# A change to a kernel

A Trainium2 kernel in Tile for eight cores. Each change is traced through the code before it is run; then its result is given, and at the end why.

## The reference

~~~python
import numpy as np
import jax
import jax.numpy as jnp
def _softmax(x, axis=-1):
    return jax.nn.softmax(x, axis=axis)
def _gelu(x):
    return jax.nn.gelu(x, approximate=True)
def _silu(x):
    return jax.nn.silu(x)
def _sigmoid(x):
    return jax.nn.sigmoid(x)
def _layernorm(x, axis=-1, eps=1e-05):
    m = jnp.mean(x, axis=axis, keepdims=True)
    v = jnp.var(x, axis=axis, keepdims=True)
    return (x - m) / jnp.sqrt(v + eps)
def _scatter_add(tgt, idx, src, axis=0):
    return tgt.at[idx].add(src)
def _segment_sum(src, seg, n):
    return jax.ops.segment_sum(src, seg, n)
kernel_name = 'mk_xattn_seq_d1_seqx_r2_1ab7d9'
def setup_float32(seed: int=0):
    np.random.seed(seed)
    _w = jnp.asarray
    def _rec_inputs():
        import jax
        import jax.numpy as jnp
        _rk = jax.random.key(0)
        x = -0.000125 + 0.9999 * jax.random.normal(jax.random.fold_in(_rk, 1), (4, 1024, 1024), jnp.float32)
        _lenS = 1024 - jax.random.randint(jax.random.fold_in(_rk, 7), (4,), 0, max(1, 1024 // 4) + 1, jnp.int32)
        _lenS2 = 2048 - jax.random.randint(jax.random.fold_in(_rk, 8), (4,), 0, max(1, 2048 // 4) + 1, jnp.int32)
        _ctx_1024P = jax.random.normal(jax.random.fold_in(_rk, 11), (4, 16, 512), jnp.float32)
        _ctx_1024c = jax.random.dirichlet(jax.random.fold_in(_rk, 511), 0.3 * jnp.ones((16,), jnp.float32), (4, 2048))
        _ctx_1024t = jnp.einsum('bsk,bkd->bsd', _ctx_1024c, _ctx_1024P)
        _ctx_1024t = _ctx_1024t * jax.lax.rsqrt(jnp.mean(jnp.square(_ctx_1024t)) + 1e-12) * 0.953939
        ctx_1024 = 4.13588e-05 + 0.999923 * (_ctx_1024t + 0.3 * jax.random.normal(jax.random.fold_in(_rk, 611), (4, 2048, 512), jnp.float32))
        return (x, ctx_1024)
    x, ctx_1024 = _rec_inputs()
    def _L0_xattn_setup():
        import jax, jax.numpy as jnp
        import numpy as np
        EPS = 1e-06
        def _rmsnorm(x, w):
            var = jnp.mean(jnp.square(x), axis=-1, keepdims=True)
            return x * jax.lax.rsqrt(var + EPS) * w
        key = jax.random.key(0)
        ks = jax.random.split(key, 6)
        B, N, M = (4, 2048, 1024)
        d_model, memory_dim = (1024, 512)
        hidden_states = jax.random.normal(ks[0], (B, N, d_model), dtype=jnp.float32)
        memory = jax.random.normal(ks[1], (B, M, memory_dim), dtype=jnp.float32)
        W_mem = jax.random.normal(ks[2], (d_model, memory_dim), dtype=jnp.float32) / np.sqrt(memory_dim)
        W_gate = jax.random.normal(ks[3], (d_model, 2 * d_model), dtype=jnp.float32) / np.sqrt(2 * d_model)
        b_gate = jax.random.normal(ks[4], (d_model,), dtype=jnp.float32) * 0.01
        norm_w = jnp.ones((d_model,), dtype=jnp.float32)
        return {'hidden_states': hidden_states, 'memory': memory, 'W_mem': W_mem, 'W_gate': W_gate, 'b_gate': b_gate, 'norm_w': norm_w}
    _L0_xattn_all = _L0_xattn_setup()
    _L0_xattn_in = {k: v for k, v in _L0_xattn_all.items() if k in ('W_mem', 'W_gate', 'b_gate', 'norm_w')}
    del _L0_xattn_all
    return {'x': x, 'ctx_1024': ctx_1024, 'L0_xattn_W_mem': _L0_xattn_in['W_mem'], 'L0_xattn_W_gate': _L0_xattn_in['W_gate'], 'L0_xattn_b_gate': _L0_xattn_in['b_gate'], 'L0_xattn_norm_w': _L0_xattn_in['norm_w']}
def reference_float32(x, ctx_1024, L0_xattn_W_mem, L0_xattn_W_gate, L0_xattn_b_gate, L0_xattn_norm_w):
    import jax
    import jax.numpy as jnp
    def _L0_xattn_ref(hidden_states, memory, W_mem, W_gate, b_gate, norm_w):
        import jax, jax.numpy as jnp
        import numpy as np
        EPS = 1e-06
        def _rmsnorm(x, w):
            var = jnp.mean(jnp.square(x), axis=-1, keepdims=True)
            return x * jax.lax.rsqrt(var + EPS) * w
        D = hidden_states.shape[-1]
        memory_proj = jnp.einsum('bme,de->bmd', memory, W_mem)
        scores = jnp.einsum('bnd,bmd->bnm', hidden_states, memory_proj) / jnp.sqrt(jnp.float32(D))
        attn = jax.nn.softmax(scores, axis=-1)
        memory_context = jnp.einsum('bnm,bmd->bnd', attn, memory_proj)
        gate_input = jnp.concatenate([hidden_states, memory_context], axis=-1)
        gate = jax.nn.sigmoid(jnp.einsum('bnf,df->bnd', gate_input, W_gate) + b_gate)
        fused = hidden_states + gate * memory_context
        return _rmsnorm(fused, norm_w)
    x = _L0_xattn_ref(x, ctx_1024, L0_xattn_W_mem, L0_xattn_W_gate, L0_xattn_b_gate, L0_xattn_norm_w)
    return x
_drawn_inputs = setup_float32
def setup_float32(seed=0):
    import zlib
    import numpy as np
    out = dict(_drawn_inputs(seed))
    spreads = {'L0_xattn_norm_w': (1.0, 0.2)}
    factors = {'L0_xattn_b_gate': 50.71}
    for name, (base, spread) in spreads.items():
        noise = np.random.default_rng([zlib.crc32(name.encode()), seed]).standard_normal(out[name].shape)
        drawn = base * np.exp(spread * noise) if base else spread * noise
        out[name] = jnp.asarray(drawn.astype(out[name].dtype))
    for name, factor in factors.items():
        out[name] = (out[name] * factor).astype(out[name].dtype)
    return out
def setup_inputs():
    return {k: jnp.asarray(v).astype(jnp.bfloat16) for k, v in setup_float32(0).items()}
def reference(**inputs):
    out = reference_float32(**{k: v.astype(jnp.float32) for k, v in inputs.items()})
    return jax.tree.map(lambda v: v.astype(jnp.bfloat16), out)
~~~

## The kernel

This version passes the check below.

~~~python
import contextlib
import itertools
import concourse.bass as bass
from concourse import mybir
from concourse.libnrt import PhysicalAddress, get_dma_mask_from_physical, logical_to_physical_core_id
BF = mybir.dt.bfloat16
F32 = mybir.dt.float32
ACT = mybir.ActivationFunctionType
ALU = mybir.AluOpType
AX = mybir.AxisListType
ENG = mybir.EngineType
def input_shard_spec():
    return {
        "x": (("core_a", "core_b"), "hbm", None),
        "ctx_1024": (("core_a", "core_b"), None, None),
    }
def kernel(tc, ins, outs):
    nc = tc.nc
    x, ctx = ins["x"], ins["ctx_1024"]
    wm, wg = ins["L0_xattn_W_mem"], ins["L0_xattn_W_gate"]
    bg, nw = ins["L0_xattn_b_gate"], ins["L0_xattn_norm_w"]
    out = outs[0]
    groups = [list(range(8))]
    with contextlib.ExitStack() as es:
        es.enter_context(nc.allow_non_contiguous_dma(reason="row broadcast"))
        big = es.enter_context(tc.tile_pool(name="big", bufs=1))
        work = es.enter_context(tc.tile_pool(name="work", bufs=2))
        small = es.enter_context(tc.tile_pool(name="small", bufs=4))
        ps = es.enter_context(tc.tile_pool(name="ps", bufs=3, space=bass.MemoryType.PSUM))
        es.enter_context(tc.manual_schedule(engines={ENG.PE, ENG.SP, ENG.Pool, ENG.DVE, ENG.Activation}))
        warm = big.tile([128, 512], BF, name="warm")
        nc.vector.memset(warm[:], 0.0)
        wps = ps.tile([128, 512], F32, name="wps", tag="t", bufs=2)
        for i in range(7):
            nc.tensor.matmul(wps[:], lhsT=warm[:, :128], rhs=warm[:], start=True, stop=True)
        mhalf = big.tile([128, 1], F32, name="mhalf")
        nc.gpsimd.memset(mhalf[:], -0.5)
        Wm = big.tile([128, 8, 512], BF, name="Wm")
        XT = big.tile([128, 8, 512], BF, name="XT")
        cT = big.tile([128, 4, 2048], BF, name="cT", tag="A")
        cN = big.tile([128, 16, 512], BF, name="cN")
        WmT = big.tile([128, 4, 1024], BF, name="WmT")
        WgT = big.tile([128, 8, 1024], BF, name="WgT")
        WsT = big.tile([128, 8, 128], BF, name="WsT")
        xN = big.tile([128, 4, 1024], BF, name="xN")
        nwb = big.tile([128, 1024], BF, name="nwb")
        bgb = big.tile([128, 1024], BF, name="bgb")
        Gm = big.tile([128, 4, 128], BF, name="Gm")
        GT = big.tile([128, 8, 4, 128], BF, name="GT")
        QT = big.tile([128, 4, 512], BF, name="QT")
        Pall = big.tile([128, 4, 2048], BF, name="Pall", tag="B")
        P = [Pall[:, i, :] for i in range(4)]
        PT = [big.tile([128, 16, 256], BF, name=f"PT{i}") for i in range(2)]
        CT = [big.tile([128, 4, 256], BF, name=f"CT{i}") for i in range(2)]
        wmr = wm.rearrange("(k p) e -> p k e", p=128)
        for a, b in ((0, 1), (1, 2), (2, 4), (4, 6), (6, 8)):
            nc.scalar.dma_start(out=Wm[:, a:b, :], in_=wmr[:, a:b, :])
            nc.sync.dma_start_transpose(out=XT[:, a:b, :], in_=x[0, :, 128 * a:128 * b])
        for c in range(4):
            nc.sync.dma_start_transpose(out=cT[:, :, 512 * c:512 * c + 512], in_=ctx[0, 512 * c:512 * c + 512, :])
        cr = ctx[0].rearrange("(t p) e -> p t e", p=128)
        for i in range(2):
            nc.sync.dma_start(out=cN[:, 8 * i:8 * i + 8, :], in_=cr[:, 8 * i:8 * i + 8, :])
        pid = nc.sync.partition_id()
        nc.sync.dma_start_transpose(out=WsT[:], in_=wg[bass.ds(pid * 128, 128), 1024:2048])
        outv = out[:, :, :].flatten().rearrange("(r q p d) -> q p r d", r=8, q=4, p=128)
        qps = [ps.tile([128, 512], F32, name=f"q{e}", tag="s" if e < 3 else "g", bufs=3) for e in range(4)]
        for k in range(8):
            for e in range(4):
                nc.tensor.matmul(qps[e][:], lhsT=Wm[:, k, 128 * e:128 * e + 128], rhs=XT[:, k, :],
                                 start=(k == 0), stop=(k == 7))
        for e in range(4):
            if e % 2:
                nc.scalar.activation(out=QT[:, e, :], in_=qps[e][:], func=ACT.Copy, scale=1.0 / 32)
            else:
                nc.vector.tensor_scalar(out=QT[:, e, :], in0=qps[e][:], scalar1=1.0 / 32, scalar2=None, op0=ALU.mult)
        nm = [small.tile([128, 4], F32, name=f"nm{i}", bufs=1) for i in range(4)]
        sm = [small.tile([128, 4], F32, name=f"sm{i}", bufs=1) for i in range(4)]
        fac = [small.tile([128, 4], F32, name=f"fac{i}", bufs=1) for i in range(4)]
        turn = itertools.count()
        def scores(qt, c):
            s = ps.tile([128, 512], F32, name="s", tag="sg"[next(turn) % 2], bufs=3)
            for e in range(4):
                nc.tensor.matmul(s[:], lhsT=QT[:, e, 128 * qt:128 * qt + 128], rhs=cT[:, e, 512 * c:512 * c + 512],
                                 start=(e == 0), stop=(e == 3))
            nc.vector.tensor_reduce(out=nm[qt][:, c:c + 1], in_=s[:], axis=AX.X, op=ALU.max, negate=True)
            if c == 3:
                gm = small.tile([128, 1], F32, name="gm")
                nc.vector.tensor_reduce(out=gm[:], in_=nm[qt][:], axis=AX.X, op=ALU.min)
                nc.scalar.activation(out=fac[qt][:], in_=nm[qt][:], func=ACT.Exp, bias=gm[:], scale=-1.0)
            nc.scalar.activation(out=P[qt][:, 512 * c:512 * c + 512], in_=s[:], func=ACT.Exp,
                                 bias=nm[qt][:, c:c + 1], scale=1.0, accum_out=sm[qt][:, c:c + 1])
        def row_factor(qt):
            tt = small.tile([128, 4], F32, name="tt")
            nc.vector.tensor_tensor(out=tt[:], in0=fac[qt][:], in1=sm[qt][:], op=ALU.mult)
            tot = small.tile([128, 1], F32, name="tot")
            nc.vector.tensor_reduce(out=tot[:], in_=tt[:], axis=AX.X, op=ALU.add)
            rec = small.tile([128, 1], F32, name="rec")
            nc.vector.reciprocal(rec[:], tot[:])
            nc.vector.tensor_scalar(out=fac[qt][:], in0=fac[qt][:], scalar1=rec[:], scalar2=None, op0=ALU.mult)
            p = P[qt]
            for c in (0, 1, 2):
                sl = slice(512 * c, 512 * c + 512)
                nc.vector.tensor_scalar(out=p[:, sl], in0=p[:, sl], scalar1=fac[qt][:, c:c + 1], scalar2=None, op0=ALU.mult)
            nc.scalar.activation(out=p[:, 1536:2048], in_=p[:, 1536:2048], func=ACT.Copy, scale=fac[qt][:, 3:4])
        def transpose_p(qt):
            nc.sync.dma_start_transpose(out=PT[qt // 2][:, :, (qt % 2) * 128:(qt % 2) * 128 + 128], in_=P[qt])
        def load_wgt(a, b):
            nc.sync.dma_start_transpose(out=WgT[:, :, a:b], in_=wg[a:b, 0:1024])
        def context(h):
            for eb in range(4):
                cp = ps.tile([128, 256], F32, name="cp", tag="t", bufs=2)
                for m in range(16):
                    nc.tensor.matmul(cp[:], lhsT=cN[:, m, 128 * eb:128 * eb + 128], rhs=PT[h][:, m, :],
                                     start=(m == 0), stop=(m == 15))
                if eb % 2:
                    nc.scalar.copy(out=CT[h][:, eb, :], in_=cp[:])
                else:
                    nc.vector.tensor_copy(out=CT[h][:, eb, :], in_=cp[:])
        for qt, c in ((0, 0), (1, 0), (0, 1), (1, 1), (0, 2), (0, 3), (1, 2)):
            scores(qt, c)
        row_factor(0)
        transpose_p(0)
        scores(1, 3)
        scores(2, 0)
        row_factor(1)
        transpose_p(1)
        nc.sync.dma_start_transpose(out=WmT[:], in_=wm[:, :])
        for qt, c in ((2, 1), (2, 2), (2, 3), (3, 0)):
            scores(qt, c)
        row_factor(2)
        transpose_p(2)
        load_wgt(0, 256)
        for c in (1, 2, 3):
            scores(3, c)
        row_factor(3)
        transpose_p(3)
        load_wgt(256, 512)
        load_wgt(512, 1024)
        nc.sync.dma_start(out=nwb[:], in_=nw[None, :].to_broadcast([128, 1024]))
        nc.sync.dma_start(out=bgb[:], in_=bg[None, :].to_broadcast([128, 1024]))
        gp = ps.tile([128, 4, 128], F32, name="gp", tag="g", bufs=3)
        for e in range(4):
            for k in range(8):
                nc.tensor.matmul(gp[:, e, :], lhsT=Wm[:, k, 128 * e:128 * e + 128], rhs=WsT[:, k, :],
                                 start=(k == 0), stop=(k == 7))
        nc.vector.tensor_copy(out=Gm[:], in_=gp[:])
        context(0)
        O = [big.tile([128, 8, 1024], BF, name=f"O{i}", tag=t) for i, t in enumerate(["A", "B", "C", "D"])]
        with tc.collective(replica_groups=groups, shared_outs=[GT[:]] + [o[:] for o in O], sems=29) as cc:
            inc = cc.remote_dma_broadcast_einops(GT[:], Gm[:], remote_sem=cc.sems[0], repeat="R p e f -> S p R e f")
            cc.wait_inc(cc.sems[0], inc, acquire=[GT[:]])
            nc.gpsimd.dma_start(out=xN[:], in_=x[0].rearrange("(t p) e -> p t e", p=128))
            context(1)
            senders = (1, 3, 5, 4, 7, 2, 6)
            def mm_x(qt, sl, lg):
                for k in range(8):
                    nc.tensor.matmul(lg[:], lhsT=XT[:, k, 128 * qt:128 * qt + 128], rhs=WgT[:, k, sl],
                                     start=(k == 0), stop=False)
            def mm_c(qt, sl, lg):
                h, o = qt // 2, (qt % 2) * 128
                for eb in range(4):
                    nc.tensor.matmul(lg[:], lhsT=CT[h][:, eb, o:o + 128], rhs=GT[:, sl.start // 128:sl.stop // 128, eb, :],
                                     start=False, stop=(eb == 3))
            def mm_m(qt, sl, mc):
                h, o = qt // 2, (qt % 2) * 128
                for eb in range(4):
                    nc.tensor.matmul(mc[:], lhsT=CT[h][:, eb, o:o + 128], rhs=WmT[:, eb, sl],
                                     start=(eb == 0), stop=(eb == 3))
            def gates(qt, splits):
                n = len(splits)
                g = work.tile([128, 1024], F32, name="g")
                ss = small.tile([128, n], F32, name="ss")
                v = small.tile([128, 1], F32, name="v")
                pre = small.tile([128, 1], F32, name="pre")
                sls = [slice(sum(splits[:i]), sum(splits[:i + 1])) for i in range(n)]
                lgs, mcs, th, u, f = {}, {}, {}, {}, {}
                def psum(i):
                    lgs[i] = ps.tile([128, splits[i]], F32, name="lg", tag="s", bufs=3)
                    mcs[i] = ps.tile([128, splits[i]], F32, name="mc", tag="g", bufs=3)
                def front(i):
                    lb = work.tile([128, splits[i]], F32, name="lb")
                    nc.vector.tensor_tensor(out=lb[:], in0=lgs[i][:], in1=bgb[:, sls[i]], op=ALU.add)
                    th[i] = work.tile([128, splits[i]], F32, name="th")
                    nc.scalar.activation(out=th[i][:], in_=lb[:], func=ACT.Tanh, scale=0.5)
                def mix(i):
                    u[i] = work.tile([128, splits[i]], F32, name="u")
                    nc.vector.scalar_tensor_tensor(out=u[i][:], in0=th[i][:], scalar=1.0, in1=mcs[i][:], op0=ALU.add, op1=ALU.mult)
                def residual(i):
                    f[i] = work.tile([128, splits[i]], F32, name="f")
                    nc.vector.scalar_tensor_tensor(out=f[i][:], in0=u[i][:], scalar=0.5, in1=xN[:, qt, sls[i]], op0=ALU.mult, op1=ALU.add)
                def square(i):
                    sq = work.tile([128, splits[i]], BF, name="sq")
                    nc.scalar.activation(out=sq[:], in_=f[i][:], func=ACT.Square, scale=1.0 / 32, accum_out=ss[:, i:i + 1])
                    (nc.vector if i == n - 1 else nc.gpsimd).tensor_tensor(out=g[:, sls[i]], in0=f[i][:], in1=nwb[:, sls[i]], op=ALU.mult)
                def presum(i):
                    if i == 0:
                        nc.vector.tensor_scalar(out=pre[:], in0=ss[:, 0:1], scalar1=1e-6, scalar2=None, op0=ALU.add)
                    else:
                        nc.vector.tensor_tensor(out=pre[:], in0=pre[:], in1=ss[:, i:i + 1], op=ALU.add)
                for i in range(n):
                    psum(i)
                    mm_x(qt, sls[i], lgs[i])
                    if qt or i:
                        mm_c(qt, sls[i], lgs[i])
                        mm_m(qt, sls[i], mcs[i])
                    else:
                        mm_m(qt, sls[i], mcs[i])
                        mm_c(qt, sls[i], lgs[i])
                front(0)
                mix(0)
                residual(0)
                square(0)
                front(1)
                mix(1)
                presum(0)
                if n == 3:
                    front(2)
                    residual(1)
                    square(1)
                    mix(2)
                    residual(2)
                    square(2)
                    presum(1)
                else:
                    residual(1)
                    square(1)
                nc.vector.scalar_tensor_tensor(out=v[:], in0=ss[:, n - 1:n], scalar=1.0, in1=pre[:], op0=ALU.mult, op1=ALU.add)
                rs = small.tile([128, 1], F32, name="rs")
                nc.gpsimd.tensor_tensor(out=rs[:], in0=v[:], in1=mhalf[:], op=ALU.pow)
                y = work.tile([128, 1024], BF, name="y")
                nc.vector.tensor_scalar(out=y[:, 0:640], in0=g[:, 0:640], scalar1=rs[:], scalar2=None, op0=ALU.mult)
                nc.scalar.activation(out=y[:, 640:1024], in_=g[:, 640:1024], func=ACT.Copy, scale=rs[:])
                sem = cc.sems[1 + 7 * qt:8 + 7 * qt]
                for arm in tc.SwitchCoreId([ENG.Pool], n=256):
                    rank = arm.logical % 8
                    ph = logical_to_physical_core_id(arm.logical - rank, arm.node_id_4, trn_type="TRN2")
                    pa = PhysicalAddress.from_phys(ph)
                    if rank:
                        cc.remote_dma(O[qt][:, rank, :], y[:], remote_sem=sem[rank - 1], pid=pa.pnc, routing_id=pa.rid,
                                      dma_engine_mask=get_dma_mask_from_physical(arm.pa.phys, ph))
                    else:
                        for r in senders:
                            mask = get_dma_mask_from_physical(
                                logical_to_physical_core_id(arm.logical + r, arm.node_id_4, trn_type="TRN2"), ph)
                            cc.wait_inc(sem[r - 1], mask.bit_count(), acquire=[O[qt][:, r, :]])
                nc.sync.dma_start(out=outv[qt][:, 0, :], in_=y[:], cond=(pid == 0))
                for r in senders:
                    nc.sync.dma_start(out=outv[qt][:, r, :], in_=O[qt][:, r, :], cond=(pid == 0))
            for qt in range(3):
                gates(qt, [512, 512])
            gates(3, [512, 384, 128])
~~~

## The check

Each version is built for the chip and then run in the instruction-level simulator with its race detector on. The run must end, and the outputs must be finite and agree with the reference within bounds. A version can fail by a data race, a semaphore race, a deadlock, NaN or inf, wrong values, a read of memory that it has not written, or a refusal by the build. The simulator fills memory that was never written with NaN and refuses most reads of bytes that still belong to an earlier tile. Tile gives a tile its slot at its first write; tiles of one tag take their slots in the order in which the code first writes them, while other ready work may be reordered; a deadlock over slots is found when the kernel is built. The race detector takes semaphore waits and drains, with what follows from them, as order. Queue order serves between TensorE's matmuls and transposes, except in the row-tile case below; on another engine it does not order a compute instruction's write after an earlier compute instruction's read, whatever the distance. It also counts as data races, when nothing orders them, two engines on one PSUM bank and 32-partition quadrant, reads included; two matmuls from different row tiles of one tiling mode into one bank and quadrant; and two Pool instructions in which different Q7 cores both read or both write the same 16 partitions, the cores being counted from each operand's start partition. A wait on an engine's compute instruction covers its earlier compute instructions. Most reads of SBUF or PSUM bytes last written under another tensor's name are refused, padding included.

## Change 1, to the kernel above

~~~diff
--- before.py
+++ after.py
@@ -35,6 +35,8 @@
             nc.tensor.matmul(wps[:], lhsT=warm[:, :128], rhs=warm[:], start=True, stop=True)
         mhalf = big.tile([128, 1], F32, name="mhalf")
         nc.gpsimd.memset(mhalf[:], -0.5)
+        one = big.tile([1, 128], BF, name="one")
+        nc.gpsimd.memset(one[:], 1.0)
         Wm = big.tile([128, 8, 512], BF, name="Wm")
         XT = big.tile([128, 8, 512], BF, name="XT")
         cT = big.tile([128, 4, 2048], BF, name="cT", tag="A")
@@ -146,13 +148,25 @@
                                  start=(k == 0), stop=(k == 7))
         nc.vector.tensor_copy(out=Gm[:], in_=gp[:])
         context(0)
-        O = [big.tile([128, 8, 1024], BF, name=f"O{i}", tag=t) for i, t in enumerate(["A", "B", "C", "D"])]
-        with tc.collective(replica_groups=groups, shared_outs=[GT[:]] + [o[:] for o in O], sems=29) as cc:
+        O = [big.tile([128, 8, 1024 if i < 3 else 1026], BF, name=f"O{i}", tag=t) for i, t in enumerate(["A", "B", "C", "D"])]
+        GH = big.tile([128, 4, 512], BF, name="GH")
+        nc.gpsimd.memset(GH[:], 0.0)
+        nc.gpsimd.memset(O[3][:], 0.0)
+        apid = nc.scalar.partition_id()
+        with tc.collective(replica_groups=groups, shared_outs=[GT[:], GH[:]] + [o[:] for o in O], sems=33) as cc:
             inc = cc.remote_dma_broadcast_einops(GT[:], Gm[:], remote_sem=cc.sems[0], repeat="R p e f -> S p R e f")
             cc.wait_inc(cc.sems[0], inc, acquire=[GT[:]])
             nc.gpsimd.dma_start(out=xN[:], in_=x[0].rearrange("(t p) e -> p t e", p=128))
             context(1)
-            senders = (1, 3, 5, 4, 7, 2, 6)
+            senders = (1, 2, 4, 5, 6, 3, 7)
+            early = (2, 6, 3, 7)
+            def arms():
+                for arm in tc.SwitchCoreId([ENG.Pool], n=256):
+                    rank = arm.logical % 8
+                    phys = [logical_to_physical_core_id(arm.logical - rank + r, arm.node_id_4, trn_type="TRN2") for r in range(8)]
+                    pa = PhysicalAddress.from_phys(phys[0])
+                    masks = [get_dma_mask_from_physical(p, phys[0]) if r else 0 for r, p in enumerate(phys)]
+                    yield rank, dict(pid=pa.pnc, routing_id=pa.rid, dma_engine_mask=masks[rank]), masks
             def mm_x(qt, sl, lg):
                 for k in range(8):
                     nc.tensor.matmul(lg[:], lhsT=XT[:, k, 128 * qt:128 * qt + 128], rhs=WgT[:, k, sl],
@@ -169,9 +183,10 @@
                                      start=(eb == 0), stop=(eb == 3))
             def gates(qt, splits):
                 n = len(splits)
+                last = n == 3
                 g = work.tile([128, 1024], F32, name="g")
+                gh = work.tile([128, 512], BF, name="gh", bufs=1)
                 ss = small.tile([128, n], F32, name="ss")
-                v = small.tile([128, 1], F32, name="v")
                 pre = small.tile([128, 1], F32, name="pre")
                 sls = [slice(sum(splits[:i]), sum(splits[:i + 1])) for i in range(n)]
                 lgs, mcs, th, u, f = {}, {}, {}, {}, {}
@@ -179,6 +194,10 @@
                     lgs[i] = ps.tile([128, splits[i]], F32, name="lg", tag="s", bufs=3)
                     mcs[i] = ps.tile([128, splits[i]], F32, name="mc", tag="g", bufs=3)
                 def front(i):
+                    if i == 2:
+                        th[i] = work.tile([128, splits[i]], F32, name="th")
+                        nc.scalar.activation(out=th[i][:], in_=lgs[i][:], func=ACT.Tanh, scale=0.5)
+                        return
                     lb = work.tile([128, splits[i]], F32, name="lb")
                     nc.vector.tensor_tensor(out=lb[:], in0=lgs[i][:], in1=bgb[:, sls[i]], op=ALU.add)
                     th[i] = work.tile([128, splits[i]], F32, name="th")
@@ -192,7 +211,8 @@
                 def square(i):
                     sq = work.tile([128, splits[i]], BF, name="sq")
                     nc.scalar.activation(out=sq[:], in_=f[i][:], func=ACT.Square, scale=1.0 / 32, accum_out=ss[:, i:i + 1])
-                    (nc.vector if i == n - 1 else nc.gpsimd).tensor_tensor(out=g[:, sls[i]], in0=f[i][:], in1=nwb[:, sls[i]], op=ALU.mult)
+                    dst = gh[:] if last and i == 0 else g[:, sls[i]]
+                    (nc.vector if i == n - 1 else nc.gpsimd).tensor_tensor(out=dst, in0=f[i][:], in1=nwb[:, sls[i]], op=ALU.mult)
                 def presum(i):
                     if i == 0:
                         nc.vector.tensor_scalar(out=pre[:], in0=ss[:, 0:1], scalar1=1e-6, scalar2=None, op0=ALU.add)
@@ -201,6 +221,8 @@
                 for i in range(n):
                     psum(i)
                     mm_x(qt, sls[i], lgs[i])
+                    if i == 2:
+                        nc.tensor.matmul(lgs[i][:], lhsT=one[:], rhs=bgb[0:1, sls[i]], start=False, stop=False)
                     if qt or i:
                         mm_c(qt, sls[i], lgs[i])
                         mm_m(qt, sls[i], mcs[i])
@@ -211,6 +233,13 @@
                 mix(0)
                 residual(0)
                 square(0)
+                if last:
+                    for rank, kw, masks in arms():
+                        if rank in early:
+                            cc.remote_dma(GH[:, early.index(rank), :], gh[:], remote_sem=cc.sems[29 + early.index(rank)], **kw)
+                        if rank == 0:
+                            for i, r in enumerate(early):
+                                cc.wait_inc(cc.sems[29 + i], masks[r].bit_count(), acquire=[GH[:, i, :]])
                 front(1)
                 mix(1)
                 presum(0)
@@ -225,28 +254,39 @@
                 else:
                     residual(1)
                     square(1)
-                nc.vector.scalar_tensor_tensor(out=v[:], in0=ss[:, n - 1:n], scalar=1.0, in1=pre[:], op0=ALU.mult, op1=ALU.add)
-                rs = small.tile([128, 1], F32, name="rs")
-                nc.gpsimd.tensor_tensor(out=rs[:], in0=v[:], in1=mhalf[:], op=ALU.pow)
-                y = work.tile([128, 1024], BF, name="y")
-                nc.vector.tensor_scalar(out=y[:, 0:640], in0=g[:, 0:640], scalar1=rs[:], scalar2=None, op0=ALU.mult)
-                nc.scalar.activation(out=y[:, 640:1024], in_=g[:, 640:1024], func=ACT.Copy, scale=rs[:])
+                y = work.tile([128, 1026], BF, name="y")
+                rs = y[:, 1024:1026].bitcast(F32)
+                nc.vector.tensor_tensor(out=pre[:], in0=ss[:, n - 1:n], in1=pre[:], op=ALU.add)
+                nc.gpsimd.tensor_tensor(out=rs, in0=pre[:], in1=mhalf[:], op=ALU.pow)
+                if last:
+                    nc.vector.tensor_scalar(out=y[:, 0:512], in0=gh[:], scalar1=rs, scalar2=None, op0=ALU.mult)
+                    nc.vector.tensor_scalar(out=y[:, 512:768], in0=g[:, 512:768], scalar1=rs, scalar2=None, op0=ALU.mult)
+                    nc.scalar.activation(out=y[:, 768:1024], in_=g[:, 768:1024], func=ACT.Copy, scale=rs)
+                else:
+                    nc.vector.tensor_scalar(out=y[:, 0:640], in0=g[:, 0:640], scalar1=rs, scalar2=None, op0=ALU.mult)
+                    nc.scalar.activation(out=y[:, 640:1024], in_=g[:, 640:1024], func=ACT.Copy, scale=rs)
                 sem = cc.sems[1 + 7 * qt:8 + 7 * qt]
-                for arm in tc.SwitchCoreId([ENG.Pool], n=256):
-                    rank = arm.logical % 8
-                    ph = logical_to_physical_core_id(arm.logical - rank, arm.node_id_4, trn_type="TRN2")
-                    pa = PhysicalAddress.from_phys(ph)
-                    if rank:
-                        cc.remote_dma(O[qt][:, rank, :], y[:], remote_sem=sem[rank - 1], pid=pa.pnc, routing_id=pa.rid,
-                                      dma_engine_mask=get_dma_mask_from_physical(arm.pa.phys, ph))
+                for rank, kw, masks in arms():
+                    if rank and last and rank in early:
+                        cc.remote_dma(O[qt][:, rank, 512:1026], y[:, 512:1026], remote_sem=sem[rank - 1], **kw)
+                    elif rank:
+                        cc.remote_dma(O[qt][:, rank, 0:1024], y[:, 0:1024], remote_sem=sem[rank - 1], **kw)
                     else:
                         for r in senders:
-                            mask = get_dma_mask_from_physical(
-                                logical_to_physical_core_id(arm.logical + r, arm.node_id_4, trn_type="TRN2"), ph)
-                            cc.wait_inc(sem[r - 1], mask.bit_count(), acquire=[O[qt][:, r, :]])
-                nc.sync.dma_start(out=outv[qt][:, 0, :], in_=y[:], cond=(pid == 0))
-                for r in senders:
-                    nc.sync.dma_start(out=outv[qt][:, r, :], in_=O[qt][:, r, :], cond=(pid == 0))
+                            part = slice(512, 1026) if last and r in early else slice(0, 1024)
+                            cc.wait_inc(sem[r - 1], masks[r].bit_count(), acquire=[O[qt][:, r, part]])
+                if last:
+                    nc.scalar.dma_start(out=outv[qt][:, 0, :], in_=y[:, 0:1024], cond=(apid == 0))
+                    for r in senders:
+                        if r in early:
+                            nc.vector.tensor_scalar(out=O[qt][:, r, 0:512], in0=GH[:, early.index(r), :],
+                                                    scalar1=O[qt][:, r, 1024:1026].bitcast(F32), scalar2=None, op0=ALU.mult)
+                            nc.sync.dma_start(out=outv[qt][:, r, :], in_=O[qt][:, r, 0:1024], cond=(pid == 0))
+                        else:
+                            nc.scalar.dma_start(out=outv[qt][:, r, :], in_=O[qt][:, r, 0:1024], cond=(apid == 0))
+                else:
+                    for r in (0,) + senders:
+                        nc.sync.dma_start(out=outv[qt][:, r, :], in_=O[qt][:, r, 0:1024] if r else y[:, 0:1024], cond=(pid == 0))
             for qt in range(3):
                 gates(qt, [512, 512])
             gates(3, [512, 384, 128])
~~~

### Trace

1. Hunks in order.
 - `one` [1,128] BF in `big`, filled with 1.0 by Pool.
 - `O[3]` widened to 1026 columns (tag D); new `GH` [128,4,512]; Pool memsets of `GH` and `O[3]`; `apid` on Activation; `GH` added to `shared_outs`; `sems=33`.
 - New sender order, `early = (2, 6, 3, 7)`, generator `arms()`.
 - `last`, `gh` (bufs=1); `v` removed.
 - `front(2)` reads PSUM directly; a K=1 bias matmul goes into `lgs[2]`.
 - `square(0)` of the last call writes `gh`.
 - New early switch sends `gh` into `GH`, semaphores 29 to 32.
 - `y` widened to 1026, `rs` becomes a bitcast view of its last two columns, `pre` replaces `v`.
 - Late sends become partial for early ranks; final stores are split between SP and Activation, with a Vector rescale into `O[3]`.

2. Space, bytes per partition with 32-byte padding. `big`: warm 1024, mhalf 32, one 256, Wm 8192, XT 8192, A 16384, cN 16384, WmT 8192, WgT 16384, WsT 2048, xN 8192, nwb 2048, bgb 2048, Gm 1024, GT 8192, QT 4096, B 16384, PT 16384, CT 4096, C 16384, D 16416, GH 4096: 176448. `work`: g 8192, gh 1024, lb, th, u, f at 4096 each, sq 2048, y 2×2080 = 4160: 31808. `small`: twelve statistics tiles 384, gm/tt/tot/rec 512, ss and pre 256: 1152. The total is 209408. The Trainium skill (SBUF) gives about 208 KiB usable, so about 3,400 remain. It fits unless something unprinted takes more.

3. `one` and the bias matmul. `lhsT=one[:]` is [1,128] and `rhs=bgb[0:1, 896:1024]` is [1,128], both BF at partition 0; the output is [128,128], every row receiving the bias. It sits after `mm_x` (start at k=0, `stop=False`) and before `mm_c` (stop at eb=3), so has_written stays set and it adds. Is K=1 a row-tile conflict in the bank? At most it occupies the row group at 0, a mode of its own beside full-height matmuls; there are no two different row tiles of one mode. The PSUM page says writes land in issue order. `one` is memset and `bgb` DMA-filled long before. Closed.

4. `front(2)` then computes Tanh(0.5·lg) on Activation from PSUM. Its slot is a bank of its own under tag "s", and the readers follow the stopping matmul. `lb` now has two writers in the last call. `th[2]` reuses the slot of `th[0]`, last read by `mix(0)`, which is earlier in Vector order. `f[2]` needs the release of `f[0]`, read by `square(0)` on Activation and Pool; Pool does that product before the early switch, so rank 0's wait does not hold it. `mix` reads `th` and `mcs` only. Closed.

5. `gh` and `g`. For qt 0 to 2, `gh` is declared but not accessed, and a slot comes only at a first write. At qt 3, Pool writes gh[0:512]; the later scaling reads `gh`, g[512:768] and g[768:1024]. g[512:896] comes from Pool at i=1 and g[896:1024] from Vector at i=2. g[0:512] is unwritten but nobody reads it. Closed with those three slices.

6. Early switch. Rank 2 sends to GH index 0 on semaphore 29, rank 6 to 1 on 30, rank 3 to 2 on 31, rank 7 to 3 on 32. Rank 0 waits per semaphore for `masks[r].bit_count()`. Sender mask is `masks[rank]`, computed from `phys[rank]` and `phys[0]`; the receiver computes the same pair. `sems=33` gives indices 0 to 32; qt 3 uses 22 to 28, so there is no sharing. Each semaphore has a single sender and a single wait.
 Could it deadlock? Rank 0's Pool stops here until four peers reach `square(0)`. Their Pool only sends in earlier switches; after the GT broadcast nothing they need comes from rank 0's later Pool work. Ranks 1, 4 and 5 have empty arms and proceed. No cycle.

7. Initial memsets against remote writes. `GH` and `O[3]` are memset locally before `tc.collective(... shared_outs=[GT[:], GH[:]] + ...)`. Could a peer's send arrive before the memset? What the collective entry itself does is not printed. The entry must order the peers' writes after local users of those buffers, since tags A and B still have `cT` and `Pall` readers before `O[0]` and `O[1]`. Declaring both buffers there places the memsets under the same entry order. In addition each peer's first remote write into them follows its wait for all GT contributions, core 0's included. No printed line breaks it.

8. `rs` inside `y`. Byte offset is 2048 in a 2052-byte row, both multiples of 4, so the fp32 view is aligned. Pool writes it first, giving `y` its slot; Vector and Activation read it as a [128,1] fp32 scalar and write columns 0 to 1023 only. In `O[3]` the view is at r·2052+2048, also a multiple of 4. A view is still the same tile, so names agree. `pre` is updated in place element for element, as `presum(1)` does: for n=2 it sums 1e-6, ss0 and ss1; for n=3, ss0 to ss2. pow takes SBUF operands only. Closed.

9. Late sends. First qt: senders ship y[0:1024] to O[qt][:, r, 0:1024], shapes equal. At qt 3, rank 2 ships y[512:1026] (514 elements) to the same range, carrying rs in the last two; rank 1 ships 0:1024. Rank 0 waits with matching slices. The increments count engines in the mask, not bytes. The DMA reads of `y` follow Pool, Vector and Activation writes by tracked dependence. The `y` slot for qt+2 needs those reads complete, unchanged in kind.

10. Final rescale, executed on every core. Core 0: Vector reads GH index and O[3][r, 1024:1026], both acquired in Pool switches, and writes O[3][r, 0:512], which no remote send touches for early r. SP then stores 0:1024. Index check: r=2 reads GH 0, r=7 reads GH 3; right. Other cores: do they read unwritten bytes? The memsets supply zeros, so 0·0 is written, finite. That closes the NaN question. Late r is stored by Activation after acquire, with `apid == 0`; each `outv[3]` row is stored exactly once: row 0 and 1, 4, 5 by Activation, 2, 6, 3, 7 by SP. The Vector operands are all start-partition 0, one tensor input each.

11. Numerics. The first 512 columns of the last tile round to BF before scaling and once after; two roundings of about 2^-9 relative each. The order of the sum is unchanged. No scaling is lost.

12. Neighbours. The Pool memsets all start at partition 0, so Q7 cores keep their own 16 partitions. Activation's final DMAs stand after all its compute, so its waits on the last switch delay nothing needed by Pool.

13. Weighing. No certain fault was found. The riskiest new access is Vector's unconditional read of `GH` and the `O[3]` tail; it is closed by `nc.gpsimd.memset(GH[:], 0.0)` and `nc.gpsimd.memset(O[3][:], 0.0)` off core 0 and by the two `wait_inc` acquires on it. Residual risk lies in the margin of about 3,400 bytes and in the unseen collective entry. The forecast is a pass.

Verdict before the run: it passes the check (chance of passing: 80 in 100).

### Result

The version produced NaN or inf.

~~~text
concourse.bass_interp.WorkerFailure: Worker process crashed during simulation: 7 (exit code 1)
Worker 7 raised bass_rust.NonfiniteError: y_2506 has 1 nan elements, 0.0015199416342412452%
~~~

## Trying a fix

Worker 7 read one NaN in `y_2506`. One element at 0.00151994 percent means 65792 elements, which is 128 × 514: the slice `y[:, 512:1026]` that early ranks send in the last call. Columns 512 to 1023 are bf16 results, but `rs = y[:, 1024:1026].bitcast(F32)` stores an fp32 factor in the last two. Read as BF, the factor's low 16 mantissa bits become a number of their own; with the eight bf16 exponent bits all ones and a nonzero fraction they read as NaN, though `rs` is finite. Change 1 set this off by sending that tail as BF. Ranks 2, 3 and 7 use the same line. The send has to move those bytes at a width at which they are numbers. Viewing both sides as F32 keeps bytes, semaphores and engine masks.

~~~diff
--- before.py
+++ after.py
@@ -269,5 +269,5 @@
                 for rank, kw, masks in arms():
                     if rank and last and rank in early:
-                        cc.remote_dma(O[qt][:, rank, 512:1026], y[:, 512:1026], remote_sem=sem[rank - 1], **kw)
+                        cc.remote_dma(O[qt][:, rank, 512:1026].bitcast(F32), y[:, 512:1026].bitcast(F32), remote_sem=sem[rank - 1], **kw)
                     elif rank:
                         cc.remote_dma(O[qt][:, rank, 0:1024], y[:, 0:1024], remote_sem=sem[rank - 1], **kw)
~~~

Both sides become 257 fp32 elements per partition. Each of the first 256 takes its exponent from a finite odd-column bf16, and the last is the finite `rs`, so no NaN pattern remains. Offsets stay multiples of 4 bytes, and space and counts are unchanged. No other printed access reads the factor columns as BF. The remaining risk is whether a remote destination accepts a bitcast view, and any later fault that this stop hid. A pass is likely. Chance of passing: 85 in 100.

The patched version passed the check.

The pass confirms that the BF view of the late send caused the stop and that the remote destination accepts a bitcast view, which the forecast had left open; the patched version was not run on a chip. The same bytes travel under the same semaphores and masks, so the patch quiets the check and gives up nothing of the change. No other printed access needs mending.

## Why change 1 failed

The rule follows from the message's element count and the passing repair: the simulator tests this transfer's operand for finiteness in the dtype of the view through which it is read. Before the change `rs` had an F32 tile of its own and was never sent, and `y` held only bf16 results.

Of 65536 low halves, 254 are bf16 NaN. Over 128 rows on four early ranks, about 2 of 512 factors would hit if those bits are uniform.

The repair silences the check; the data moved were already right. The Trainium skill (DMA) ties a cast to differing source and destination dtypes and gives memcpy as the default, and the receiver reads the factor back through `.bitcast(F32)`.

On a chip this transfer would move the bits unchanged; only the checker objects (not run).

The trace in hindsight. Step 9 stopped short at a true sentence: "rank 2 ships y[512:1026] (514 elements) to the same range, carrying rs in the last two". It compared shapes and never asked in which dtype the fp32 bytes were read. Step 8 checked the view's alignment, write order and tile name but not the dtype of later reads, so its "Closed." was premature. Step 10 closed "the NaN question" on the memsets and the products alone.

Step 6 is also false in "Rank 0's Pool stops here": `cc.wait_inc` executes nothing by default, and later accesses of the acquired buffers wait. Steps 4, 7 and 12 lean on the same picture. In step 7 the peers' sends follow GT through `mm_c`, which reads `GT` on the way to `gh` and `y`. The space total in step 2 recounts to 209408, and the patched version leaves it as it was.

To carry over. When a change packs fp32 values into a BF tile through `bitcast`, check every later access covering those columns, DMAs included, for the dtype it declares: the low halves can read as bf16 NaN or inf and stop the simulator's finiteness check.
